# Decoder kernel start-up: presets split between GpSimd and Vector, earlier first loads and matmuls, separate step orders for the fill, steady and drain iterations

A Trainium2 kernel in raw Bass, reviewed for correctness before it was run.

## The reference

~~~python
import numpy as np
import jax
import jax.numpy as jnp
def _softmax(x, axis=-1):
    return jax.nn.softmax(x, axis=axis)
def _gelu(x):
    return jax.nn.gelu(x, approximate=True)
def _silu(x):
    return jax.nn.silu(x)
def _sigmoid(x):
    return jax.nn.sigmoid(x)
def _layernorm(x, axis=-1, eps=1e-05):
    m = jnp.mean(x, axis=axis, keepdims=True)
    v = jnp.var(x, axis=axis, keepdims=True)
    return (x - m) / jnp.sqrt(v + eps)
def _scatter_add(tgt, idx, src, axis=0):
    return tgt.at[idx].add(src)
def _segment_sum(src, seg, n):
    return jax.ops.segment_sum(src, seg, n)
kernel_name = 'mk_decoder_postln_d1_seqx_r4_4934c6'
def setup_inputs(seed: int=0):
    np.random.seed(seed)
    _w = jnp.asarray
    def _rec_inputs():
        import jax
        import jax.numpy as jnp
        _rk = jax.random.key(seed)
        x = -0.0002928 + 1 * jax.random.normal(jax.random.fold_in(_rk, 1), (8, 112, 256), jnp.float32)
        _lenS = 112 - jax.random.randint(jax.random.fold_in(_rk, 7), (8,), 0, max(1, 112 // 4) + 1, jnp.int32)
        _lenS2 = 375 - jax.random.randint(jax.random.fold_in(_rk, 8), (8,), 0, max(1, 375 // 4) + 1, jnp.int32)
        _ctx_1024P = jax.random.normal(jax.random.fold_in(_rk, 11), (8, 16, 256), jnp.float32)
        _ctx_1024c = jax.random.dirichlet(jax.random.fold_in(_rk, 511), 0.3 * jnp.ones((16,), jnp.float32), (8, 375))
        _ctx_1024t = jnp.einsum('bsk,bkd->bsd', _ctx_1024c, _ctx_1024P)
        _ctx_1024t = _ctx_1024t * jax.lax.rsqrt(jnp.mean(jnp.square(_ctx_1024t)) + 1e-12) * 0.953939
        ctx_1024 = -1.39393e-06 + 0.999914 * (_ctx_1024t + 0.3 * jax.random.normal(jax.random.fold_in(_rk, 611), (8, 375, 256), jnp.float32))
        _validS = jnp.arange(112)[None, :] < _lenS[:, None]
        _validS2 = jnp.arange(375)[None, :] < _lenS2[:, None]
        _causal = jnp.tril(jnp.ones((112, 112), dtype=bool))
        mask_Bx1x1xS2_ik0 = jnp.where(jnp.broadcast_to(_validS2[:, None, None, :], (8, 1, 1, 375)), 0, 1).astype(jnp.int32)
        return (x, ctx_1024, mask_Bx1x1xS2_ik0)
    x, ctx_1024, mask_Bx1x1xS2_ik0 = _rec_inputs()
    def _L0_attn_setup():
        import jax, jax.numpy as jnp
        import numpy as np
        import math
        D_MODEL = 256
        NHEAD = 16
        M = 64
        D_K = D_MODEL // NHEAD
        EPS = 1e-06
        def create_orf(key, d_k, m):
            k1, k2 = jax.random.split(key)
            n_blocks = math.ceil(m / d_k)
            blocks = jax.random.normal(k1, (n_blocks, d_k, d_k), dtype=jnp.float32)
            q, _ = jnp.linalg.qr(blocks)
            scale = jnp.linalg.norm(jax.random.normal(k2, (m, d_k), dtype=jnp.float32), axis=1)
            return scale[:, None] * q.reshape(-1, d_k)[:m]
        def feature_map(x, orf):
            m, d_k = orf.shape
            proj = x @ orf.T / d_k ** 0.25
            norm = jnp.sum(x * x, axis=-1, keepdims=True) / (2.0 * math.sqrt(d_k))
            return (jnp.exp(proj - norm) + EPS) / math.sqrt(m)
        key = jax.random.key(seed)
        ks = jax.random.split(key, 10)
        s = 1.0 / math.sqrt(D_MODEL)
        inp = {'x': jax.random.normal(ks[0], (4, 1024, D_MODEL), dtype=jnp.float32)}
        names = ['q', 'k', 'v', 'o']
        for i, n in enumerate(names):
            inp[f'W{n}'] = jax.random.uniform(ks[1 + 2 * i], (D_MODEL, D_MODEL), dtype=jnp.float32, minval=-s, maxval=s)
            inp[f'b{n}'] = jax.random.uniform(ks[2 + 2 * i], (D_MODEL,), dtype=jnp.float32, minval=-s, maxval=s)
        inp['orf'] = create_orf(ks[9], D_K, M)
        return inp
    _L0_attn_all = _L0_attn_setup()
    _L0_attn_in = {k: v for k, v in _L0_attn_all.items() if k in ('Wq', 'bq', 'Wk', 'bk', 'Wv', 'bv', 'Wo', 'bo', 'orf')}
    del _L0_attn_all
    def _L0_xattn_setup():
        import jax, jax.numpy as jnp
        import numpy as np
        D_MODEL = 256
        N_HEADS = 16
        D_V = D_MODEL // N_HEADS
        key = jax.random.key(seed)
        k1, k2, k3, k4, k5, k6 = jax.random.split(key, 6)
        N, L = (2, 512)
        return {'queries': jax.random.normal(k1, (N, L, D_MODEL), jnp.float32), 'keys': jax.random.normal(k2, (N, L, D_MODEL), jnp.float32), 'values': jax.random.normal(k3, (N, L, D_MODEL), jnp.float32), 'mask': jax.random.randint(k4, (N, 1, 1, L), 0, 2).astype(jnp.int32), 'fc_w': jax.random.normal(k5, (D_MODEL, D_MODEL), jnp.float32) / np.sqrt(D_MODEL).astype(np.float32), 'fc_b': jax.random.normal(k6, (D_MODEL,), jnp.float32) * 0.01}
    _L0_xattn_all = _L0_xattn_setup()
    _L0_xattn_in = {k: v for k, v in _L0_xattn_all.items() if k in ('fc_w', 'fc_b')}
    del _L0_xattn_all
    def _L0_ffn_setup():
        import jax, jax.numpy as jnp
        import numpy as np
        E = 8
        H = 256
        D = 256
        TOP_K = 2
        key = jax.random.key(seed)
        k0, k1, k2, k3 = jax.random.split(key, 4)
        x = jax.random.normal(k0, (1, 512, H), dtype=jnp.float32)
        router_w = jax.random.normal(k1, (E, H), dtype=jnp.float32) * (1.0 / np.sqrt(H))
        up_proj = jax.random.normal(k2, (E, H, 2 * D), dtype=jnp.float32) * (1.0 / np.sqrt(H))
        down_proj = jax.random.normal(k3, (E, D, H), dtype=jnp.float32) * (1.0 / np.sqrt(D))
        return {'x': x, 'router_w': router_w, 'up_proj': up_proj, 'down_proj': down_proj}
    _L0_ffn_all = _L0_ffn_setup()
    _L0_ffn_in = {k: v for k, v in _L0_ffn_all.items() if k in ('router_w', 'up_proj', 'down_proj')}
    del _L0_ffn_all
    return {'x': x, 'ctx_1024': ctx_1024, 'mask_Bx1x1xS2_ik0': mask_Bx1x1xS2_ik0, 'L0_attn_Wq': _L0_attn_in['Wq'], 'L0_attn_bq': _L0_attn_in['bq'], 'L0_attn_Wk': _L0_attn_in['Wk'], 'L0_attn_bk': _L0_attn_in['bk'], 'L0_attn_Wv': _L0_attn_in['Wv'], 'L0_attn_bv': _L0_attn_in['bv'], 'L0_attn_Wo': _L0_attn_in['Wo'], 'L0_attn_bo': _L0_attn_in['bo'], 'L0_attn_orf': _L0_attn_in['orf'], 'L0_xattn_fc_w': _L0_xattn_in['fc_w'], 'L0_xattn_fc_b': _L0_xattn_in['fc_b'], 'L0_ffn_router_w': _L0_ffn_in['router_w'], 'L0_ffn_up_proj': _L0_ffn_in['up_proj'], 'L0_ffn_down_proj': _L0_ffn_in['down_proj']}
def reference(x, ctx_1024, mask_Bx1x1xS2_ik0, L0_attn_Wq, L0_attn_bq, L0_attn_Wk, L0_attn_bk, L0_attn_Wv, L0_attn_bv, L0_attn_Wo, L0_attn_bo, L0_attn_orf, L0_xattn_fc_w, L0_xattn_fc_b, L0_ffn_router_w, L0_ffn_up_proj, L0_ffn_down_proj):
    import jax
    import jax.numpy as jnp
    def _L0_attn_ref(x, Wq, bq, Wk, bk, Wv, bv, Wo, bo, orf):
        import jax, jax.numpy as jnp
        import numpy as np
        import math
        D_MODEL = 256
        NHEAD = 16
        M = 64
        D_K = D_MODEL // NHEAD
        EPS = 1e-06
        def create_orf(key, d_k, m):
            k1, k2 = jax.random.split(key)
            n_blocks = math.ceil(m / d_k)
            blocks = jax.random.normal(k1, (n_blocks, d_k, d_k), dtype=jnp.float32)
            q, _ = jnp.linalg.qr(blocks)
            scale = jnp.linalg.norm(jax.random.normal(k2, (m, d_k), dtype=jnp.float32), axis=1)
            return scale[:, None] * q.reshape(-1, d_k)[:m]
        def feature_map(x, orf):
            m, d_k = orf.shape
            proj = x @ orf.T / d_k ** 0.25
            norm = jnp.sum(x * x, axis=-1, keepdims=True) / (2.0 * math.sqrt(d_k))
            return (jnp.exp(proj - norm) + EPS) / math.sqrt(m)
        B, L, D = x.shape
        H, dh = (NHEAD, D // NHEAD)
        def split(y):
            return y.reshape(B, L, H, dh).transpose(0, 2, 1, 3).reshape(B * H, L, dh)
        q = feature_map(split(x @ Wq.T + bq), orf)
        k = feature_map(split(x @ Wk.T + bk), orf)
        v = split(x @ Wv.T + bv)
        kv = jnp.einsum('nlm,nld->nmd', k, v)
        ksum = jnp.sum(k, axis=1)
        buf = jnp.concatenate([kv, ksum[..., None]], axis=-1)
        out = jnp.einsum('nlm,nmd->nld', q, buf)
        out = out[..., :-1] / out[..., -1:]
        out = out.reshape(B, H, L, dh).transpose(0, 2, 1, 3).reshape(B, L, D)
        return out @ Wo.T + bo
    def _L0_xattn_ref(queries, keys, values, mask, fc_w, fc_b):
        import jax, jax.numpy as jnp
        import numpy as np
        D_MODEL = 256
        N_HEADS = 16
        D_V = D_MODEL // N_HEADS
        N, Lq, _ = queries.shape
        Lk = keys.shape[1]
        q = queries.reshape(N, Lq, N_HEADS, D_V).transpose(0, 2, 1, 3)
        k = keys.reshape(N, Lk, N_HEADS, D_V)
        v = values.reshape(N, Lk, N_HEADS, D_V)
        energy = jnp.einsum('nhqd,nkhd->nhqk', q, k)
        energy = jnp.where(mask == 0, -jnp.inf, energy)
        attn = jax.nn.softmax(energy / jnp.sqrt(jnp.float32(D_MODEL)), axis=-1)
        out = jnp.einsum('nhqk,nkhd->nqhd', attn, v).reshape(N, Lq, N_HEADS * D_V)
        return out @ fc_w.T + fc_b
    def _L0_ffn_ref(x, router_w, up_proj, down_proj):
        import jax, jax.numpy as jnp
        import numpy as np
        E = 8
        H = 256
        D = 256
        TOP_K = 2
        B, T, _ = x.shape
        xt = x.reshape(-1, H)
        N = xt.shape[0]
        logits = jnp.einsum('nh,eh->ne', xt, router_w)
        probs = jax.nn.softmax(logits, axis=-1)
        scores, expert_idx = jax.lax.top_k(probs, TOP_K)
        scores = scores / jnp.sum(scores, axis=-1, keepdims=True)
        gate = jnp.zeros((N, E), dtype=xt.dtype).at[jnp.arange(N)[:, None], expert_idx].add(scores)
        h = jnp.einsum('nh,ehd->end', xt, up_proj)
        hidden = jax.nn.silu(h[..., :D]) * h[..., D:]
        out_e = jnp.einsum('end,edh->enh', hidden, down_proj)
        out = jnp.einsum('ne,enh->nh', gate, out_e)
        return out.reshape(B, T, H)
    x = _layernorm(x + _L0_attn_ref(x, L0_attn_Wq, L0_attn_bq, L0_attn_Wk, L0_attn_bk, L0_attn_Wv, L0_attn_bv, L0_attn_Wo, L0_attn_bo, L0_attn_orf), axis=-1)
    x = _layernorm(x + _L0_xattn_ref(x, ctx_1024, ctx_1024, mask_Bx1x1xS2_ik0, L0_xattn_fc_w, L0_xattn_fc_b), axis=-1)
    x = _layernorm(x + _L0_ffn_ref(x, L0_ffn_router_w, L0_ffn_up_proj, L0_ffn_down_proj), axis=-1)
    return x
_drawn_inputs = setup_inputs
def setup_inputs(seed=0):
    import zlib
    import numpy as np
    out = dict(_drawn_inputs(seed))
    spreads = {}
    factors = {'L0_attn_bq': 15.396, 'L0_attn_bk': 25.47}
    for name, (base, spread) in spreads.items():
        noise = np.random.default_rng([zlib.crc32(name.encode()), seed]).standard_normal(out[name].shape)
        drawn = base * np.exp(spread * noise) if base else spread * noise
        out[name] = jnp.asarray(drawn.astype(out[name].dtype))
    for name, factor in factors.items():
        out[name] = (out[name] * factor).astype(out[name].dtype)
    return out
~~~

## The kernel before

This version passed the check below.

Parts that the change does not touch are left out, as marked.

~~~python
from contextlib import ExitStack
import concourse.bass as bass
from concourse import mybir
F32 = mybir.dt.float32
F16 = mybir.dt.float16
I32 = mybir.dt.int32
U32 = mybir.dt.uint32
ACT = mybir.ActivationFunctionType
ALU = mybir.AluOpType
AX_X = mybir.AxisListType.X
B, T, D = 8, 112, 256
S2, CH = 375, 125
NC = S2 // CH
H, DH, M = 16, 16, 64
KT = D // 128
E, DE = 8, 256
PAIRS = H // 2
QUADS = H // 4
V1 = DH + 1
FEATURE_EPS = 1e-6
LN_EPS = 1e-5
SHIFT = 64.0
BIG = 60000.0
WSCALE = 64.0
EXPERTS = (["up_a0", "up_b0", "up_a1", "up_b1"]
           + [f"{s}{e - 2 * (s == 'down')}" for e in range(2, E) for s in ("up_a", "up_b", "down")]
           + ["gap", f"down{E - 2}", f"down{E - 1}", "finish", "store"])
MAIN = """
    B.max0 A.qk B.max1 C B.max2 C.route1 A.v B.max3 C A.k_features B.max4 C C.route2 B.max5 C A.q_features B.max6 C
    A.high0 B.max7 C B.shift C C A.kv B.unit0 B.unit1 C A.read B.unit2 B.unit3 C A.low0 A.normalize B.unit4 A.high1 B.unit5 C
    A.low1 A.turn B.unit6 B.unit7 C A.low2 B.unit8 A.output B.unit9 C A.low3 B.unit10 B.unit11 C A.apply B.gather C
    B.normalize C B.turn C A.pack B.output C C B.apply C C C B.turn_x C C B.logits C C C
"""
def order():
    experts = iter(EXPERTS)
    steps = [("C", next(experts)) if s == "C" else tuple(s.split(".")) for s in MAIN.split()]
    assert next(experts, None) is None
    return steps
ORDER = order()
LAG = {"A": 0, "B": 1, "C": 2}
class Count:
    def __init__(self, nc, ctx, name, per=1):
        self.sem = ctx.enter_context(nc.semaphore(name))
        self.per = per
        nc.sync.sem_inc(self.sem, 2 * self.per)
    def at(self, b, k=None):
        return b * self.per + (2 * self.per + (self.per if k is None else k))
    def back(self, b, depth=1):
        return b * self.per + (3 - depth) * self.per
class Landing:
    def __init__(self, nc, ctx, name, n=1):
        self.rise = 16 * n
        self.sem = [ctx.enter_context(nc.semaphore(f"{name}{p}")) for p in range(2)]
# ... lines 54 to 59 left out
def build(nc, x_rows, x_cols, ctx_cols, ctx_rows, mask, w_q, w_k, w_v, w_o, w_fc, b_qk, b_v, b_o, b_fc,
          orf_rows, w_router, w_experts, ident, picks, out):
    with ExitStack() as ctx:
        def sb(name, shape, dt=F32):
            return ctx.enter_context(nc.sbuf_tensor(name, shape, dt))
        def bank(name):
            return ctx.enter_context(nc.psum_tensor(name, [128, 512], F32))
        def sem(name):
            return ctx.enter_context(nc.semaphore(name))
# ... lines 69 to 74 left out
        EW = KT * 2 * DE + DE // 128 * D
        NX = 3
# ... lines 77 to 113 left out
        NP = 4
# ... lines 115 to 139 left out
        NH = 4
# ... lines 141 to 188 left out
        x2t_mm, x2h_ready, x2l_ready, lg_mm, lg_ready = count("x2t_mm"), count("x2h_ready"), count("x2l_ready"), count("lg_mm"), count("lg_ready")
        route = count("route", 8)
        ee_ready, gate_ready = count("ee_ready"), count("gate_ready")
        hd_high, hd_low = count("hd_high", E), count("hd_low", E)
        up_mm, th_ready, w1_ready, hd_ready = (count(n, E) for n in ("up_mm", "th_ready", "w1_ready", "hd_ready"))
        dn_mm, acc_ready = count("dn_mm", E), count("acc_ready", E)
        stc_ready, mvc_ready, rsc_ready = count("stc_ready"), count("mvc_ready"), count("rsc_ready", 2)
        y_ready = count("y_ready")
        waited = sem("waited")
        def hold(eng, sem_, value):
            eng.wait_ge(sem_, value)
            eng.sem_inc(waited, 1)
        PRESETS = 13
        block = ctx.enter_context(nc.Block())
        def iteration(steps, i, half, stages):
            for stage, step in ORDER:
                if step in EXPERTS and "W" in stages:
                    n = EXPERTS.index(step)
                    if ("W", "split") in steps and n % 6 == 1 and n // 6 < E // 2:
                        steps["W", "split"](i * (E // 2) + n // 6)
                elif stage in stages and (stage, step) in steps:
                    steps[stage, step](i - LAG[stage], (half - LAG[stage]) % 2)
        def pipeline(eng, steps):
            iteration(steps, 0, 0, "AW")
            iteration(steps, 1, 1, "ABW")
            with eng.Fori(2, B - 1, 2) as i:
                iteration(steps, i, 0, "ABC")
                iteration(steps, i + 1, 1, "ABC")
            iteration(steps, B, B % 2, "BC")
            iteration(steps, B + 1, (B + 1) % 2, "C")
        @block.sync
        def _(sp):
            def load_x(b, p):
                sp.wait_ge(xbo_ready.sem, xbo_ready.back(b, 2))
                sp.wait_ge(v_mm.sem, v_mm.back(b, 2))
                sp.dma_start(xc[:, p], x_cols[bass.ds(b, 1)].rearrange("o p k t -> (o p) k t")).then_inc(x_in.sem[p], 16)
                sp.dma_start(xr[0:T, p, :], x_rows[bass.ds(b, 1)].rearrange("o t d -> (o t) d")).then_inc(x_in.sem[p], 16)
            def load_context(b, p):
                sp.wait_ge(kp_low.sem, kp_low.back(b, 2))
                for r in range(3):
                    sp.dma_start(kc[32 * r:32 * r + 32, p], ctx_cols[bass.ds(b, 1)].rearrange("o r g s -> (o r) g s")).then_inc(ctx_in.sem[p], 16)
                sp.wait_ge(pv_mm.sem, pv_mm.back(b, 2))
                sp.dma_start(vx[:, p], ctx_rows[bass.ds(b, 1)].rearrange("o s c h v -> (o s) c h v")).then_inc(v_in.sem[p], 16)
                sp.wait_ge(s_mm.sem, s_mm.back(b, 2))
                sp.dma_start(kp[97:98, p], mask_h[0:1, bass.ds(b * S2, S2)].rearrange("o (u s) -> o u s", u=1).to_broadcast([1, PAIRS, S2])).then_inc(mrow_in.sem[p], 16)
            for dst, src, done in (
                    (wqk[:, 0], w_q, qk_weights_in), (wqk[:, 1], w_k, qk_weights_in), (bqk[:], b_qk, qk_weights_in),
                    (orf[:], orf_rows, qk_weights_in), (wv[:], w_v, v_weights_in), (bv[:], b_v, v_weights_in),
                    (idn[:], ident, consts_in), (pick[:], picks, consts_in), (mask_i[:], mask, mask_in)):
                if src is w_v:
                    sp.wait_ge(presets, 1)
                    load_x(0, 0)
                sp.dma_start(dst, src).then_inc(done, 16)
            sp.wait_ge(mask_ready, 1)
            sp.wait_ge(presets, PRESETS)
            load_context(0, 0)
            for dst, src in ((bo[0:T], b_o), (wo[:], w_o), (wr[:], w_router), (wfc[:], w_fc), (bfc[0:T], b_fc)):
                sp.dma_start(dst, src).then_inc(tail_weights_in, 16)
            for e in range(2):
                sp.dma_start(wex[:, e % NX], w_experts[:, e]).then_inc(experts_in[e], 16)
            load_x(1, 1)
            load_context(1, 1)
            for e in range(2, E):
                if e >= NX:
                    sp.wait_ge(low_weights, 1 + e - NX + 1)
                sp.dma_start(wex[:, e % NX], w_experts[:, e]).then_inc(experts_in[e], 16)
            with sp.Fori(2, B - 1, 2) as b:
                load_x(b, 0)
                load_context(b, 0)
                load_x(b + 1, 1)
                load_context(b + 1, 1)
            for b in (B - 2, B - 1):
                sp.wait_ge(y_out.sem[b % 2], y_out.at(b, b % 2))
        @block.tensor
        def _(pe):
            def a_qk(b, p):
                if isinstance(b, int) and b == 0:
                    pe.wait_ge(qk_weights_in, 4 * 16)
                pe.wait_ge(x_in.sem[p], x_in.at(b, p))
                pe.wait_ge(ra_ready.sem, ra_ready.back(b))
                for n in range(2):
                    for c in range(KT):
                        for k in range(KT):
                            mm = nc.tensor.matmul(pa[0][:, (n * KT + c) * T:(n * KT + c + 1) * T],
                                                  wqk[:, n, k, c * 128:c * 128 + 128], xc[:, p, k],
                                                  start=(k == 0), stop=(k == KT - 1))
                mm.then_inc(qk_mm.sem, 1)
            def a_v(b, p):
                if isinstance(b, int) and b == 0:
                    pe.wait_ge(v_weights_in, 2 * 16)
                pe.wait_ge(qp_ready.sem, qp_ready.back(b))
                for k in range(KT):
                    mm = nc.tensor.matmul(pa[1][0:T, 0:D], xc[:, p, k], wv[:, k], start=(k == 0), stop=(k == KT - 1))
                mm.then_inc(v_mm.sem, 1)
            def a_k_features(b, p):
                pe.wait_ge(squares.sem, squares.at(b))
                for i in range(2):
                    if i == 1:
                        pe.wait_ge(v_ready.sem, v_ready.at(b))
                    for t in (2 * i, 2 * i + 1):
                        mm = nc.tensor.matmul(pa[i][0:T, (t % 2) * 256:(t % 2) * 256 + 256], qk[:, 1, t], orf[:],
                                              start=True, stop=True)
                    mm.then_inc(kf_mm.sem, 1)
            def a_q_features(b, p):
                for u in range(2):
                    pe.wait_ge(kf_exp.sem, kf_exp.at(b, u + 1))
                    mm = nc.tensor.matmul(pa[u][:, 0:4 * T], orf[:, u * 128:u * 128 + 128],
                                          qk[:, 0].rearrange("p t n -> p (t n)"), start=True, stop=True)
                    mm.then_inc(qf_mm.sem, 1)
            def a_kv(b, p):
                pe.wait_ge(kf_ready.sem, kf_ready.at(b))
                pe.wait_ge(qf_exp.sem, qf_exp.at(b, 1))
                for h in range(H):
                    r, c = 64 * (h % 2), h * V1
                    mm = nc.tensor.matmul(pa[0][r:r + 64, c:c + V1], kf[0:T, h * M:(h + 1) * M], v1[:, h],
                                          start=True, stop=True)
                mm.then_inc(kv_mm.sem, 1)
            def a_read(b, p):
                pe.wait_ge(bd_ready.sem, bd_ready.at(b))
                pe.wait_ge(qf_ready.sem, qf_ready.at(b))
                for j in range(PAIRS):
                    r, c = 64 * (j % 2), j // 2
                    mm = nc.tensor.matmul(pa[1][r:r + 64, c * T:(c + 1) * T], bd[:, j], qf[:, j % 2, j // 2],
                                          start=True, stop=True)
                mm.then_inc(ao_mm.sem, 1)
            def a_normalize(b, p):
                if isinstance(b, int) and b == 0:
                    pe.wait_ge(consts_in, 2 * 16)
                pe.wait_ge(ao_ready.sem, ao_ready.at(b))
                for c in range(4):
                    mm = nc.tensor.transpose(pa[0][0:T, c * 128:c * 128 + 128], ao[:, c], idn[:])
                mm.then_inc(aot_mm.sem, 1)
            def a_turn(b, p):
                pe.wait_ge(an_ready.sem, an_ready.at(b))
                for k in range(KT):
                    mm = nc.tensor.transpose(pa[1][:, k * T:(k + 1) * T], an[:, k * 128:k * 128 + 128], idn[0:T, 0:T])
                mm.then_inc(ant_mm.sem, 1)
            def a_output(b, p):
                if isinstance(b, int) and b == 0:
                    pe.wait_ge(tail_weights_in, 5 * 16)
                pe.wait_ge(ant_ready.sem, ant_ready.at(b))
# ... lines 330 to 332 left out
            def a_pack(b, p):
                pe.wait_ge(qs_ready.sem, qs_ready.at(b))
                if isinstance(b, int) and b == 0:
                    pe.wait_ge(ident_ready, 1)
                dst = pa[1][:, 0:PAIRS * T // 2].bitcast(F16)
                for g in range(PAIRS):
                    mm = nc.tensor.transpose(dst[:, g * T:(g + 1) * T], qs[:, g], idh[0:T, 0:T])
                mm.then_inc(qp_mm.sem, 1)
            def b_max(n):
                def step(b, p):
                    if n == 0:
                        pe.wait_ge(qp_ready.sem, qp_ready.at(b))
# ... lines 345 to 373 left out
            def b_unit(u):
                def step(b, p):
                    q, c = u // NC, u % NC
                    if u < 2:
# ... lines 378 to 410 left out
            def b_logits(b, p):
# ... lines 412 to 420 left out
                mm.then_inc(lg_mm.sem, 1)
            def c_up(e, half):
                def step(b, p):
                    if half == 0:
                        if e == 0:
# ... lines 426 to 429 left out
                        else:
                            pe.wait_ge(hd_ready.sem, hd_ready.back(b))
                    for m in (2 * half, 2 * half + 1):
                        n = 0
                        for ws, xs in ((wex_l, x2h), (wex_h, x2l), (wex_h, x2h)):
                            for k in range(KT):
# ... lines 436 to 438 left out
                                n += 1
                    if half:
                        mm.then_inc(up_mm.sem, 1)
                return step
            def c_down(e):
                def step(b, p):
                    pe.wait_ge(hd_low.sem, hd_low.at(b, e + 1))
                    if e == 0:
                        pe.wait_ge(acc_ready.sem, acc_ready.back(b))
                    else:
                        pe.wait_ge(acc_ready.sem, acc_ready.at(b, e))
                    n = 0
                    for hs, ws in ((hd_l, wex_h), (hd_h, wex_l), (hd_h, wex_h)):
                        for k in range(2):
                            c = KT * 2 * DE + k * D
                            mm = nc.tensor.matmul(pd[0:T, 0:D], hs[:, e % NH, k * T:(k + 1) * T], ws[:, e, c:c + D],
                                                  start=(n == 0), stop=(n == 5))
                            n += 1
                    mm.then_inc(dn_mm.sem, 1)
                return step
            pe.wait_ge(presets, PRESETS)
            pe.wait_ge(vector_presets, 2)
            pipeline(pe, {
                ("A", "qk"): a_qk, ("A", "v"): a_v, ("A", "k_features"): a_k_features, ("A", "q_features"): a_q_features,
                ("A", "kv"): a_kv, ("A", "read"): a_read, ("A", "normalize"): a_normalize, ("A", "turn"): a_turn,
                ("A", "output"): a_output, ("A", "pack"): a_pack,
                ("B", "shift"): b_shift, ("B", "gather"): b_gather, ("B", "normalize"): b_normalize, ("B", "turn"): b_turn,
                ("B", "output"): b_output, ("B", "turn_x"): b_turn_x, ("B", "logits"): b_logits,
            } | {("B", f"max{n}"): b_max(n) for n in range(H // 2)} | {("B", f"unit{u}"): b_unit(u) for u in range(QUADS * NC)}
              | {("C", f"up_{'ab'[h]}{e}"): c_up(e, h) for e in range(E) for h in range(2)}
              | {("C", f"down{e}"): c_down(e) for e in range(E)})
        @block.scalar
        def _(act):
            def a_qk(b, p):
                act.wait_ge(qk_ready.sem, qk_ready.at(b))
                act.wait_ge(qf_mm.sem, qf_mm.back(b))
                nc.scalar.activation(qk[64:128].rearrange("p n t m -> p (n t m)"), qk[0:64].rearrange("p n t m -> p (n t m)"),
                                     ACT.Square).then_inc(squares.sem, 1)
            def a_high(n):
                def step(b, p):
                    act.wait_ge(ctx_in.sem[p], ctx_in.at(b, p))
                    act.wait_ge(s_mm.sem, s_mm.back(b, 2))
                    g = slice(4 * n, 4 * n + 4)
                    nc.scalar.copy(kp[0:96, p, g].rearrange("p g s -> p (g s)"),
                                   kc[:, p, g].rearrange("p g s -> p (g s)")).then_inc(kp_high.sem, 1)
                return step
            def a_k_features(b, p):
                for i in range(2):
# ... lines 487 to 496 left out
            def a_kv(b, p):
                act.wait_ge(kv_mm.sem, kv_mm.at(b))
                act.wait_ge(ao_mm.sem, ao_mm.back(b))
                kv = pa[0][:, 0:PAIRS * 2 * V1].rearrange("p (j d) -> p j d", d=2 * V1)
                nc.scalar.copy(bd[0:64, :, 0:V1], kv[0:64, :, 0:V1]).then_inc(bd_ready.sem, 1)
                nc.scalar.copy(bd[64:128, :, V1:2 * V1], kv[64:128, :, V1:2 * V1]).then_inc(bd_ready.sem, 1)
            def a_read(b, p):
                act.wait_ge(ao_mm.sem, ao_mm.at(b))
                act.wait_ge(aot_mm.sem, aot_mm.back(b))
                nc.scalar.copy(ao[:].rearrange("p c t -> p (c t)"), pa[1][:, 0:4 * T]).then_inc(ao_ready.sem, 1)
            def a_turn(b, p):
                act.wait_ge(ant_mm.sem, ant_mm.at(b))
                act.wait_ge(wo_mm.sem, wo_mm.back(b))
                nc.scalar.copy(ant[:].rearrange("p k t -> p (k t)"), pa[1][:, 0:KT * T]).then_inc(ant_ready.sem, 1)
            def b_shift(b, p):
                for n in range(2):
                    act.wait_ge(nmt_mm.sem, nmt_mm.at(b, n + 1))
                    src = psc[n][:, 0:8 * T // 2].bitcast(F16)
                    nc.scalar.copy(qp[96:97, p, 4 * n:4 * n + 4].rearrange("p g h t -> p (g h t)"),
                                   src[96:97, 0:8 * T]).then_inc(nmrow_ready.sem, 1)
            def b_unit(u):
                def step(b, p):
                    act.wait_ge(s_mm.sem, s_mm.at(b, u + 1))
                    if u >= NP:
# ... lines 521 to 526 left out
            def b_gather(b, p):
                act.wait_ge(pv_mm.sem, pv_mm.at(b))
                act.wait_ge(bot_mm.sem, bot_mm.back(b))
                nc.scalar.copy(bo2[:].rearrange("p c t -> p (c t)"), ppv[:, 0:4 * T]).then_inc(bo2_ready.sem, 1)
            def b_turn(b, p):
                act.wait_ge(bnt_mm.sem, bnt_mm.at(b))
                act.wait_ge(fc_mm.sem, fc_mm.back(b))
                nc.scalar.copy(bnt[:].rearrange("p k t -> p (k t)"), psc[1][:, 0:KT * T]).then_inc(bnt_ready.sem, 1)
            def b_turn_x(b, p):
                act.wait_ge(x2t_mm.sem, x2t_mm.at(b))
                act.wait_ge(up_mm.sem, up_mm.back(b, 2))
                nc.scalar.copy(x2h[:, p].rearrange("p k t -> p (k t)"), psc[1][:, 0:KT * T]).then_inc(x2h_ready.sem, 1)
            def c_route1(b, p):
                act.wait_ge(route.sem, route.at(b, 2))
                nc.scalar.activation(ee[:], m8[:, 0:2], ACT.Exp, bias=nm0[:, 0:1]).then_inc(ee_ready.sem, 1)
            def tanh(b, p, e):
                act.wait_ge(up_mm.sem, up_mm.at(b, e + 1))
                if e >= 2:
                    act.wait_ge(w1_ready.sem, w1_ready.at(b, e - 1))
                else:
                    act.wait_ge(w1_ready.sem, w1_ready.back(b))
                nc.scalar.activation(th[:, e % 2], pu[e % 2][:, 0:2 * T], ACT.Tanh, scale=0.5 / WSCALE).then_inc(th_ready.sem, 1)
            def high(b, p, e):
                act.wait_ge(hd_ready.sem, hd_ready.at(b, e + 1))
                if e >= NH:
                    act.wait_ge(dn_mm.sem, dn_mm.at(b, e - NH + 1))
                else:
                    act.wait_ge(dn_mm.sem, dn_mm.back(b))
                nc.scalar.copy(hd_h[:, e % NH], hd[:, e % 2]).then_inc(hd_high.sem, 1)
            def c_step(*parts):
                def step(b, p):
                    for part, e in parts:
                        part(b, p, e)
                return step
            def c_store(b, p):
                act.wait_ge(y_ready.sem, y_ready.at(b))
                act.dma_start(out[bass.ds(b, 1)].rearrange("o t d -> (o t) d"), yo[:, p]).then_inc(y_out.sem[p], 16)
            def w_split(e):
                if e == 0:
                    act.wait_ge(tail_weights_in, 5 * 16)
                    nc.scalar.mul(wr_h[:].rearrange("p k e -> p (k e)"), wr[:].rearrange("p k e -> p (k e)"),
                                  WSCALE).then_inc(high_weights, 1)
                act.wait_ge(experts_in[e], 16)
                nc.scalar.mul(wex_h[:, e], wex[:, e % NX], WSCALE).then_inc(high_weights, 1)
            act.wait_ge(presets, PRESETS)
            pipeline(act, {
                ("A", "qk"): a_qk, ("A", "high0"): a_high(0), ("A", "high1"): a_high(1), ("A", "k_features"): a_k_features,
                ("A", "q_features"): a_q_features, ("A", "kv"): a_kv, ("A", "read"): a_read, ("A", "turn"): a_turn,
                ("B", "shift"): b_shift, ("B", "gather"): b_gather, ("B", "turn"): b_turn, ("B", "turn_x"): b_turn_x,
                ("C", "route1"): c_route1, ("W", "split"): w_split, ("C", "store"): c_store,
            } | {("B", f"unit{u}"): b_unit(u) for u in range(QUADS * NC)}
              | {("C", "up_b0"): c_step((tanh, 0)), ("C", "up_b1"): c_step((tanh, 1), (high, 0)), ("C", "gap"): c_step((high, E - 1))}
              | {("C", f"up_b{e}"): c_step((tanh, e)) for e in range(2, E)} | {("C", "up_b2"): c_step((high, 1), (tanh, 2))}
              | {("C", f"up_a{e}"): c_step((high, e - 1)) for e in range(3, E)})
        @block.vector
        def _(dve):
            def statistics(b, src, stats, mean_var, st, mv):
                nc.vector.bn_stats(stats[:], src).then_inc(st.sem, 1)
                hold(dve, st.sem, st.at(b))
                nc.vector.bn_aggr(mean_var[0:T], stats[:]).then_inc(mv.sem, 1)
            def normalized(b, src, mean_var, rs, rsr, dst, done):
                dve.wait_ge(rsr.sem, rsr.at(b))
                nc.vector.tensor_scalar(dst, src, mean_var[0:T, 0:1], rs[0:T, 1:2], ALU.subtract, ALU.mult).then_inc(done.sem, 1)
            def a_qk(b, p):
                dve.wait_ge(qk_mm.sem, qk_mm.at(b))
                dve.wait_ge(qf_mm.sem, qf_mm.back(b))
                dst = qk[0:64].rearrange("p n (c w) t -> p (n c) w t", w=2)
                for w in range(2):
                    rows = slice(64 * w, 64 * w + 64)
                    nc.vector.tensor_tensor(dst[:, :, w], pa[0][rows, 0:4 * T].rearrange("p (c t) -> p c t", c=4),
                                            bqk[rows].rearrange("p n c -> p (n c)").unsqueeze(2).to_broadcast([64, 4, T]),
                                            ALU.add).then_inc(qk_ready.sem, 1)
            def a_v(b, p):
                if isinstance(b, int) and b == 0:
                    dve.wait_ge(v_weights_in, 2 * 16)
                dve.wait_ge(v_mm.sem, v_mm.at(b))
                dve.wait_ge(kv_mm.sem, kv_mm.back(b))
                nc.vector.tensor_tensor(v1[:, :, 0:DH], pa[1][0:T, 0:D].rearrange("p (h d) -> p h d", h=H),
                                        bv[:].rearrange("p (h d) -> p h d", h=H), ALU.add).then_inc(v_ready.sem, 1)
            def a_low(n):
                def step(b, p):
                    dve.wait_ge(kp_high.sem, kp_high.at(b, n // 2 + 1))
                    g = slice(2 * n, 2 * n + 2)
# ... lines 610 to 612 left out
            def a_normalize(b, p):
                dve.wait_ge(aot_mm.sem, aot_mm.at(b))
                sums = pa[0][0:T, 0:512].rearrange("p (j r) -> p j r", j=PAIRS)[:, :, 0:2 * V1].rearrange(
                    "p j (h d) -> p j h d", h=2)
                nc.vector.reciprocal(rda[:].rearrange("p (j h) -> p j h", h=2), sums[:, :, :, DH]).then_inc(rda_ready.sem, 1)
                dve.wait_ge(rda_ready.sem, rda_ready.at(b))
                dve.wait_ge(ant_mm.sem, ant_mm.back(b))
# ... lines 620 to 629 left out
            def a_apply(b, p):
# ... lines 631 to 637 left out
                dve.wait_ge(qs_ready.sem, qs_ready.at(b, 1))
                nc.vector.tensor_tensor(qs[:, :, 32:64], x1_v, qs[:, :, 0:32], ALU.subtract).then_inc(qs_ready.sem, 1)
            def a_pack(b, p):
                dve.wait_ge(qp_mm.sem, qp_mm.at(b))
                dve.wait_ge(s_mm.sem, s_mm.back(b, 2))
                src = pa[1][:, 0:PAIRS * T // 2].bitcast(F16).rearrange("p (g t) -> p g t", g=PAIRS)
                for h in range(2):
                    nc.vector.tensor_scalar(qp[:, p, :, h], src, pick[:, h:h + 1], None, ALU.mult).then_inc(qp_ready.sem, 1)
            def b_max(n):
                def step(b, p):
                    for h in (2 * n, 2 * n + 1):
                        dve.wait_ge(max_mm.sem, max_mm.at(b, h + 1))
# ... lines 650 to 653 left out
            def b_shift(b, p):
                dve.wait_ge(max_ready.sem, max_ready.at(b))
                dve.wait_ge(nmt_mm.sem, nmt_mm.back(b))
                nc.vector.tensor_scalar(nm[:], mx[:], -1.0 / SHIFT, None, ALU.mult).then_inc(nm_ready.sem, 1)
            def b_normalize(b, p):
                dve.wait_ge(bot_mm.sem, bot_mm.at(b))
                sums = psc[0][0:T, 0:512].rearrange("p (h r) -> p h r", h=H)
                nc.vector.reciprocal(rdb[:].unsqueeze(2), sums[:, :, DH:V1]).then_inc(rdb_ready.sem, 1)
                dve.wait_ge(rdb_ready.sem, rdb_ready.at(b))
                dve.wait_ge(bnt_mm.sem, bnt_mm.back(b))
                nc.vector.tensor_tensor(bn[:].rearrange("p (h d) -> p h d", h=H), sums[:, :, 0:DH],
                                        rdb[:].unsqueeze(2).to_broadcast([T, H, DH]), ALU.mult).then_inc(bn_ready.sem, 1)
            def b_output(b, p):
                dve.wait_ge(fc_mm.sem, fc_mm.at(b))
# ... lines 668 to 678 left out
            def b_logits(b, p):
                dve.wait_ge(lg_mm.sem, lg_mm.at(b))
                dve.wait_ge(route.sem, route.back(b))
                nc.vector.tensor_scalar(lg[:], psc[0][0:T, 0:E], 1.0 / WSCALE, None, ALU.mult).then_inc(lg_ready.sem, 1)
            def c_route1(b, p):
                hold(dve, lg_ready.sem, lg_ready.at(b))
                nc.vector.max(m8[:], lg[:]).then_inc(route.sem, 1)
                dve.wait_ge(route.sem, route.at(b, 1))
                nc.vector.tensor_scalar(nm0[:], m8[:, 0:1], -1.0, None, ALU.mult).then_inc(route.sem, 1)
                nc.vector.max_index(i8[:], m8[:], lg[:]).then_inc(route.sem, 1)
                dve.wait_ge(route.sem, route.at(b, 3))
# ... lines 690 to 715 left out
            def hidden(b, p, e):
# ... lines 717 to 724 left out
                if e >= 2:
                    dve.wait_ge(hd_low.sem, hd_low.at(b, e - 1))
                else:
                    dve.wait_ge(hd_low.sem, hd_low.back(b))
                nc.vector.scalar_tensor_tensor(out=hd[:, e % 2], in0=w1[:, e % 2], scalar=1.0 / WSCALE ** 2,
                                               in1=pu[e % 2][:, 2 * T:4 * T], op0=ALU.mult, op1=ALU.mult).then_inc(hd_ready.sem, 1)
            def c_step(*parts):
                def step(b, p):
                    for part, e in parts:
                        part(b, p, e)
                return step
            def c_finish(b, p):
                gated(b, p, E - 1)
                dve.wait_ge(acc_ready.sem, acc_ready.at(b))
                statistics(b, acc[:, (E - 1) % 2], stc, mvc, stc_ready, mvc_ready)
            def c_store(b, p):
                dve.wait_ge(y_out.sem[p], y_out.back(b, p))
                normalized(b, acc[:, (E - 1) % 2], mvc, rsc, rsc_ready, yo[:, p], y_ready)
            def w_split(e):
                if e == 0:
                    dve.wait_ge(high_weights, 1)
                    nc.vector.scalar_tensor_tensor(out=wr_l[:].rearrange("p k e -> p (k e)"), in0=wr[:].rearrange("p k e -> p (k e)"),
                                                   scalar=WSCALE, in1=wr_h[:].rearrange("p k e -> p (k e)"),
                                                   op0=ALU.mult, op1=ALU.subtract).then_inc(low_weights, 1)
                dve.wait_ge(high_weights, e + 2)
                nc.vector.scalar_tensor_tensor(out=wex_l[:, e], in0=wex[:, e % NX], scalar=WSCALE, in1=wex_h[:, e],
                                               op0=ALU.mult, op1=ALU.subtract).then_inc(low_weights, 1)
            dve.wait_ge(mask_in, 16)
            nc.vector.tensor_scalar(mask_h[:], mask_i[:], 0.0, -BIG, ALU.is_equal, ALU.mult).then_inc(mask_ready, 1)
            nc.vector.memset(ppv[:], 0.0).then_inc(vector_presets, 1)
            nc.vector.memset(v1[:, :, DH:V1], 1.0).then_inc(vector_presets, 1)
            dve.wait_ge(consts_in, 2 * 16)
            nc.vector.tensor_copy(idh[:], idn[:]).then_inc(ident_ready, 1)
            dve.wait_ge(presets, PRESETS)
            dve.wait_ge(qk_weights_in, 4 * 16)
            pipeline(dve, {
                ("A", "qk"): a_qk, ("A", "v"): a_v, ("A", "normalize"): a_normalize, ("A", "output"): a_output,
                ("A", "apply"): a_apply, ("A", "pack"): a_pack,
                ("B", "shift"): b_shift, ("B", "normalize"): b_normalize, ("B", "output"): b_output, ("B", "apply"): b_apply,
                ("B", "turn_x"): b_turn_x, ("B", "logits"): b_logits, ("W", "split"): w_split,
                ("C", "route1"): c_route1, ("C", "route2"): c_route2, ("C", "finish"): c_finish, ("C", "store"): c_store,
            } | {("A", f"low{n}"): a_low(n) for n in range(4)} | {("B", f"max{n}"): b_max(n) for n in range(H // 2)}
              | {("C", "up_a1"): c_step((hidden, 0)), ("C", "up_a2"): c_step((hidden, 1)), ("C", "gap"): c_step((gated, E - 3)),
                 ("C", f"down{E - 1}"): c_step((gated, E - 2))}
              | {("C", f"down{e - 2}"): c_step((hidden, e)) for e in range(2, E)}
              | {("C", f"up_a{e + 3}"): c_step((gated, e)) for e in range(E - 3)})
        @block.gpsimd
        def _(pool):
            def inverse_root(b, mv, mean_var, rs, rsr):
                hold(pool, mv.sem, mv.at(b))
                nc.gpsimd.tensor_scalar(rs[:, 0:1], mean_var[:, 1:2], LN_EPS, 1.0, ALU.add, ALU.mult).then_inc(rsr.sem, 1)
                pool.wait_ge(rsr.sem, rsr.at(b, 1))
                nc.gpsimd.tensor_tensor(rs[:, 1:2], rs[:, 0:1], pick[:, 2 + E:3 + E], ALU.pow).then_inc(rsr.sem, 1)
            def a_k_features(b, p):
                for i in range(2):
# ... lines 780 to 786 left out
            def a_kv(b, p):
                pool.wait_ge(x_in.sem[p], x_in.at(b, p))
                pool.wait_ge(ra_ready.sem, ra_ready.back(b))
                if isinstance(b, int) and b == 0:
                    pool.wait_ge(tail_weights_in, 5 * 16)
                nc.gpsimd.tensor_tensor(xbo[:], xr[:, p], bo[:], ALU.add).then_inc(xbo_ready.sem, 1)
            def a_output(b, p):
                inverse_root(b, mva_ready, mva, rsa, rsa_ready)
# ... lines 795 to 800 left out
            def low(e):
                def step(b, p):
                    pool.wait_ge(hd_high.sem, hd_high.at(b, e + 1))
                    if e >= NH:
                        pool.wait_ge(dn_mm.sem, dn_mm.at(b, e - NH + 1))
                    else:
                        pool.wait_ge(dn_mm.sem, dn_mm.back(b))
                    nc.gpsimd.tensor_tensor(hd_l[:, e % NH], hd[:, e % 2], hd_h[:, e % NH], ALU.subtract).then_inc(hd_low.sem, 1)
                return step
            def c_finish(b, p):
                inverse_root(b, mvc_ready, mvc, rsc, rsc_ready)
            for n, (ap, value) in enumerate((
                    (xr[96:128], 0.0), (kf[96:128], 0.0), (bo[96:128], 0.0), (bfc[96:128], 0.0), (x1[96:128], 0.0),
                    (mva[:], 1.0), (mvb[:], 1.0), (mvc[:], 1.0), (bd[:], 0.0), (qs[:, :, 96:128], 0.0),
                    (kp[96:128], 0.0), (qs[:, :, 97:98], BIG), (kp[96:97], SHIFT))):
                if n:
                    pool.wait_ge(presets, n)
                nc.gpsimd.memset(ap, value).then_inc(presets, 1)
            pool.wait_ge(presets, PRESETS)
            pool.wait_ge(consts_in, 2 * 16)
            pipeline(pool, {
                ("A", "k_features"): a_k_features, ("A", "q_features"): a_q_features, ("A", "kv"): a_kv,
                ("A", "output"): a_output, ("B", "shift"): b_shift, ("B", "output"): b_output, ("C", "finish"): c_finish,
                ("C", "up_b1"): low(0), ("C", "up_b2"): low(1), ("C", "gap"): low(E - 1),
            } | {("C", f"up_a{e + 1}"): low(e) for e in range(2, E - 1)})
def kernel(**inputs):
    import numpy as np
# ... lines 828 to 833 left out
    def every_token(v):
        return np.broadcast_to(v, (T, D))
    orf_rows = np.zeros((128, 4, M), np.float32)
    for h in range(4):
        orf_rows[h * DH:(h + 1) * DH, h] = f["L0_attn_orf"].T
        orf_rows[64 + h * DH:64 + (h + 1) * DH, h] = -0.25
    picks = np.zeros((128, 2 + E + 1), np.float32)
    for p in range(128):
        picks[p, 0] = p >= 96 or p % 32 < DH
        picks[p, 1] = p >= 96 or p % 32 >= DH
    picks[:, 2:2 + E] = np.arange(E)
# ... lines 845 to 867 left out
    for name, a in arrays.items():
        a = np.ascontiguousarray(a)
        feeds[f"in_{name}"] = a
        args[name] = nc.dram_tensor(f"in_{name}", a.shape, mybir.dt.from_np(a.dtype), kind="ExternalInput").ap()
    args["out"] = nc.dram_tensor("out", (B, T, D), F32, kind="ExternalOutput").ap()
# ... lines 873 to 876 left out
~~~

## The change

The change shortens the start and the end of the three-stage pipeline. The `kp` presets move from GpSimd to Vector and the `idh` copy moves to Scalar. The first `xc` load is issued right after `w_q`, and TensorE waits for presets only at the first steps that read them. The single filtered order becomes `FIRST`, `SECOND`, `MAIN`, `DRAIN` and `LAST`, so the fill and drain iterations run a sequence suited to the stages they hold.

~~~diff
--- before.py
+++ after.py
@@ -24,20 +24,37 @@
 WSCALE = 64.0
 EXPERTS = (["up_a0", "up_b0", "up_a1", "up_b1"]
            + [f"{s}{e - 2 * (s == 'down')}" for e in range(2, E) for s in ("up_a", "up_b", "down")]
            + ["gap", f"down{E - 2}", f"down{E - 1}", "finish", "store"])
+FIRST = """
+    A.qk A.v A.k_features W A.q_features W A.kv A.read W A.normalize A.turn A.output A.apply A.high0 A.low0 A.high1
+    A.low1 A.pack A.low2 A.low3 W
+"""
+SECOND = """
+    B.max0 A.qk B.max1 B.max2 A.v B.max3 A.k_features B.max4 B.max5 A.q_features B.max6
+    A.high0 B.max7 W B.shift A.kv B.unit0 B.unit1 A.read B.unit2 B.unit3 A.low0 A.normalize B.unit4 A.high1 B.unit5
+    A.low1 A.turn B.unit6 B.unit7 W A.low2 B.unit8 A.output B.unit9 A.low3 B.unit10 B.unit11 A.apply B.gather
+    B.normalize W B.turn A.pack B.output W B.apply B.turn_x B.logits
+"""
 MAIN = """
     B.max0 A.qk B.max1 C B.max2 C.route1 A.v B.max3 C A.k_features B.max4 C C.route2 B.max5 C A.q_features B.max6 C
     A.high0 B.max7 C B.shift C C A.kv B.unit0 B.unit1 C A.read B.unit2 B.unit3 C A.low0 A.normalize B.unit4 A.high1 B.unit5 C
     A.low1 A.turn B.unit6 B.unit7 C A.low2 B.unit8 A.output B.unit9 C A.low3 B.unit10 B.unit11 C A.apply B.gather C
     B.normalize C B.turn C A.pack B.output C C B.apply C C C B.turn_x C C B.logits C C C
 """
-def order():
-    experts = iter(EXPERTS)
-    steps = [("C", next(experts)) if s == "C" else tuple(s.split(".")) for s in MAIN.split()]
-    assert next(experts, None) is None
+DRAIN = """
+    B.max0 B.max1 C B.max2 C.route1 B.max3 C B.max4 C C.route2 B.max5 C B.max6 C
+    B.max7 C B.shift C C B.unit0 B.unit1 C B.unit2 B.unit3 C B.unit4 B.unit5 C
+    B.unit6 B.unit7 C B.unit8 B.unit9 C B.unit10 B.unit11 C B.gather C
+    B.normalize C B.turn C B.output C C B.apply C C C B.turn_x C C B.logits C C C
+"""
+LAST = "C.route1 C.route2" + " C" * len(EXPERTS)
+def order(text):
+    experts, splits = iter(EXPERTS), iter(range(E))
+    steps = [("C", next(experts)) if s == "C" else ("W", next(splits)) if s == "W" else tuple(s.split("."))
+             for s in text.split()]
+    assert ("C", "gap") not in steps or next(experts, None) is None
     return steps
-ORDER = order()
 LAG = {"A": 0, "B": 1, "C": 2}
 class Count:
     def __init__(self, nc, ctx, name, per=1):
         self.sem = ctx.enter_context(nc.semaphore(name))
@@ -197,26 +214,24 @@
         waited = sem("waited")
         def hold(eng, sem_, value):
             eng.wait_ge(sem_, value)
             eng.sem_inc(waited, 1)
-        PRESETS = 13
+        PRESETS, VECTOR_PRESETS = 11, 4
         block = ctx.enter_context(nc.Block())
-        def iteration(steps, i, half, stages):
-            for stage, step in ORDER:
-                if step in EXPERTS and "W" in stages:
-                    n = EXPERTS.index(step)
-                    if ("W", "split") in steps and n % 6 == 1 and n // 6 < E // 2:
-                        steps["W", "split"](i * (E // 2) + n // 6)
-                elif stage in stages and (stage, step) in steps:
+        def iteration(steps, text, i, half):
+            for stage, step in order(text):
+                if stage == "W" and ("W", "split") in steps:
+                    steps["W", "split"](i * (E // 2) + step)
+                elif (stage, step) in steps:
                     steps[stage, step](i - LAG[stage], (half - LAG[stage]) % 2)
         def pipeline(eng, steps):
-            iteration(steps, 0, 0, "AW")
-            iteration(steps, 1, 1, "ABW")
+            iteration(steps, FIRST, 0, 0)
+            iteration(steps, SECOND, 1, 1)
             with eng.Fori(2, B - 1, 2) as i:
-                iteration(steps, i, 0, "ABC")
-                iteration(steps, i + 1, 1, "ABC")
-            iteration(steps, B, B % 2, "BC")
-            iteration(steps, B + 1, (B + 1) % 2, "C")
+                iteration(steps, MAIN, i, 0)
+                iteration(steps, MAIN, i + 1, 1)
+            iteration(steps, DRAIN, B, B % 2)
+            iteration(steps, LAST, B + 1, (B + 1) % 2)
         @block.sync
         def _(sp):
             def load_x(b, p):
                 sp.wait_ge(xbo_ready.sem, xbo_ready.back(b, 2))
@@ -230,18 +245,19 @@
                 sp.wait_ge(pv_mm.sem, pv_mm.back(b, 2))
                 sp.dma_start(vx[:, p], ctx_rows[bass.ds(b, 1)].rearrange("o s c h v -> (o s) c h v")).then_inc(v_in.sem[p], 16)
                 sp.wait_ge(s_mm.sem, s_mm.back(b, 2))
                 sp.dma_start(kp[97:98, p], mask_h[0:1, bass.ds(b * S2, S2)].rearrange("o (u s) -> o u s", u=1).to_broadcast([1, PAIRS, S2])).then_inc(mrow_in.sem[p], 16)
+            sp.dma_start(wqk[:, 0], w_q).then_inc(qk_weights_in, 16)
+            sp.dma_start(xc[:, 0], x_cols[0]).then_inc(x_in.sem[0], 16)
             for dst, src, done in (
-                    (wqk[:, 0], w_q, qk_weights_in), (wqk[:, 1], w_k, qk_weights_in), (bqk[:], b_qk, qk_weights_in),
-                    (orf[:], orf_rows, qk_weights_in), (wv[:], w_v, v_weights_in), (bv[:], b_v, v_weights_in),
-                    (idn[:], ident, consts_in), (pick[:], picks, consts_in), (mask_i[:], mask, mask_in)):
-                if src is w_v:
-                    sp.wait_ge(presets, 1)
-                    load_x(0, 0)
+                    (wqk[:, 1], w_k, qk_weights_in), (bqk[:], b_qk, qk_weights_in), (orf[:], orf_rows, qk_weights_in),
+                    (wv[:], w_v, v_weights_in), (bv[:], b_v, v_weights_in), (mask_i[:], mask, mask_in),
+                    (idn[:], ident, consts_in), (pick[:], picks, consts_in)):
                 sp.dma_start(dst, src).then_inc(done, 16)
+            sp.wait_ge(presets, 1)
+            sp.dma_start(xr[0:T, 0, :], x_rows[0]).then_inc(x_in.sem[0], 16)
             sp.wait_ge(mask_ready, 1)
-            sp.wait_ge(presets, PRESETS)
+            sp.wait_ge(vector_presets, VECTOR_PRESETS)
             load_context(0, 0)
             for dst, src in ((bo[0:T], b_o), (wo[:], w_o), (wr[:], w_router), (wfc[:], w_fc), (bfc[0:T], b_fc)):
                 sp.dma_start(dst, src).then_inc(tail_weights_in, 16)
             for e in range(2):
@@ -295,16 +311,20 @@
                     mm = nc.tensor.matmul(pa[u][:, 0:4 * T], orf[:, u * 128:u * 128 + 128],
                                           qk[:, 0].rearrange("p t n -> p (t n)"), start=True, stop=True)
                     mm.then_inc(qf_mm.sem, 1)
             def a_kv(b, p):
+                if isinstance(b, int) and b == 0:
+                    pe.wait_ge(vector_presets, VECTOR_PRESETS)
                 pe.wait_ge(kf_ready.sem, kf_ready.at(b))
                 pe.wait_ge(qf_exp.sem, qf_exp.at(b, 1))
                 for h in range(H):
                     r, c = 64 * (h % 2), h * V1
                     mm = nc.tensor.matmul(pa[0][r:r + 64, c:c + V1], kf[0:T, h * M:(h + 1) * M], v1[:, h],
                                           start=True, stop=True)
                 mm.then_inc(kv_mm.sem, 1)
             def a_read(b, p):
+                if isinstance(b, int) and b == 0:
+                    pe.wait_ge(presets, PRESETS)
                 pe.wait_ge(bd_ready.sem, bd_ready.at(b))
                 pe.wait_ge(qf_ready.sem, qf_ready.at(b))
                 for j in range(PAIRS):
                     r, c = 64 * (j % 2), j // 2
@@ -455,10 +475,8 @@
                                                   start=(n == 0), stop=(n == 5))
                             n += 1
                     mm.then_inc(dn_mm.sem, 1)
                 return step
-            pe.wait_ge(presets, PRESETS)
-            pe.wait_ge(vector_presets, 2)
             pipeline(pe, {
                 ("A", "qk"): a_qk, ("A", "v"): a_v, ("A", "k_features"): a_k_features, ("A", "q_features"): a_q_features,
                 ("A", "kv"): a_kv, ("A", "read"): a_read, ("A", "normalize"): a_normalize, ("A", "turn"): a_turn,
                 ("A", "output"): a_output, ("A", "pack"): a_pack,
@@ -568,8 +586,10 @@
                                   WSCALE).then_inc(high_weights, 1)
                 act.wait_ge(experts_in[e], 16)
                 nc.scalar.mul(wex_h[:, e], wex[:, e % NX], WSCALE).then_inc(high_weights, 1)
             act.wait_ge(presets, PRESETS)
+            act.wait_ge(consts_in, 2 * 16)
+            nc.scalar.copy(idh[:], idn[:]).then_inc(ident_ready, 1)
             pipeline(act, {
                 ("A", "qk"): a_qk, ("A", "high0"): a_high(0), ("A", "high1"): a_high(1), ("A", "k_features"): a_k_features,
                 ("A", "q_features"): a_q_features, ("A", "kv"): a_kv, ("A", "read"): a_read, ("A", "turn"): a_turn,
                 ("B", "shift"): b_shift, ("B", "gather"): b_gather, ("B", "turn"): b_turn, ("B", "turn_x"): b_turn_x,
@@ -748,15 +768,17 @@
                                                    op0=ALU.mult, op1=ALU.subtract).then_inc(low_weights, 1)
                 dve.wait_ge(high_weights, e + 2)
                 nc.vector.scalar_tensor_tensor(out=wex_l[:, e], in0=wex[:, e % NX], scalar=WSCALE, in1=wex_h[:, e],
                                                op0=ALU.mult, op1=ALU.subtract).then_inc(low_weights, 1)
+            nc.vector.memset(kp[96:128], 0.0).then_inc(vector_presets, 1)
+            dve.wait_ge(vector_presets, 1)
+            nc.vector.memset(kp[96:97], SHIFT).then_inc(vector_presets, 1)
+            nc.vector.memset(ppv[:], 0.0).then_inc(vector_presets, 1)
+            nc.vector.memset(v1[:, :, DH:V1], 1.0).then_inc(vector_presets, 1)
             dve.wait_ge(mask_in, 16)
             nc.vector.tensor_scalar(mask_h[:], mask_i[:], 0.0, -BIG, ALU.is_equal, ALU.mult).then_inc(mask_ready, 1)
-            nc.vector.memset(ppv[:], 0.0).then_inc(vector_presets, 1)
-            nc.vector.memset(v1[:, :, DH:V1], 1.0).then_inc(vector_presets, 1)
+            dve.wait_ge(presets, PRESETS)
             dve.wait_ge(consts_in, 2 * 16)
-            nc.vector.tensor_copy(idh[:], idn[:]).then_inc(ident_ready, 1)
-            dve.wait_ge(presets, PRESETS)
             dve.wait_ge(qk_weights_in, 4 * 16)
             pipeline(dve, {
                 ("A", "qk"): a_qk, ("A", "v"): a_v, ("A", "normalize"): a_normalize, ("A", "output"): a_output,
                 ("A", "apply"): a_apply, ("A", "pack"): a_pack,
@@ -811,9 +833,9 @@
                 inverse_root(b, mvc_ready, mvc, rsc, rsc_ready)
             for n, (ap, value) in enumerate((
                     (xr[96:128], 0.0), (kf[96:128], 0.0), (bo[96:128], 0.0), (bfc[96:128], 0.0), (x1[96:128], 0.0),
                     (mva[:], 1.0), (mvb[:], 1.0), (mvc[:], 1.0), (bd[:], 0.0), (qs[:, :, 96:128], 0.0),
-                    (kp[96:128], 0.0), (qs[:, :, 97:98], BIG), (kp[96:97], SHIFT))):
+                    (qs[:, :, 97:98], BIG))):
                 if n:
                     pool.wait_ge(presets, n)
                 nc.gpsimd.memset(ap, value).then_inc(presets, 1)
             pool.wait_ge(presets, PRESETS)
~~~

## The check

The check is the build for the chip, then a run in the instruction-level simulator with its race detector on. The run must end, and the outputs must be finite and agree with the reference within bounds. The ways it can end:

A. it passes
B. a data race: two accesses to the same memory (SBUF, PSUM or DRAM) that nothing orders, a PSUM bank conflict among them
C. a semaphore race: a wait that different increments can meet, or an increment or clear that is not ordered with a wait and can change what the wait sees
D. deadlock or hang: instructions wait on each other for ever, whether the build finds the cycle, the simulator stops, or the run times out
E. NaN or inf turns up in an output or on the way
F. wrong values: finite, but they differ from the reference by more than the check allows
G. a read of memory that was never written or still holds another tile's data, or an access out of bounds
H. the build refuses the kernel: no space, an operand or instruction that the hardware rules do not allow, or a check of the builder such as low-precision accumulation
I. the chip stops the program with an error

## The review, before the run

**Step orders.** `MAIN` and `DRAIN` each hold 27 `C` tokens, and `EXPERTS` has 4 + 18 + 5 = 27 names. `FIRST` and `SECOND` hold four `W` each, so splits 0..3 and 4..7 run once. `DRAIN` is `MAIN` without stage A. `LAST` puts both route steps before `up_a0`; routing needs only `lg_ready` and its own chain, so no cycle appears.

**Weight splits.** Sync waits for `low_weights` ≥ e − 1 before it loads expert e ≥ 3. Expert 3 needs 2, which split 0 gives. Expert 7 needs 6, which split 4 gives, and split 4 comes before split 7 in `SECOND`. Split 7 still precedes `B.turn_x` on Vector, so ordering carried by `x2l_ready` survives.

**Preset counts.** The GpSimd list now has 11 entries and `PRESETS` is 11. Vector increments `vector_presets` four times, and the second `kp` memset waits for the first. No wait asks for an unreachable count.

**TensorE without its opening waits.** `a_qk`, `a_v` and the two feature steps read `wqk`, `xc`, `wv`, `orf` and `qk`, and none of these has a preset. `v1` is covered by the `vector_presets` wait in `a_kv`. `bd` is covered by the `presets` wait in `a_read`. `kf` is also ordered through its producers, which run after `presets`. `idh` is now written by Scalar after `consts_in`, and `a_pack` waits for `ident_ready`. These are safe.

**`kp`.** Row 97 is loaded after `sp.wait_ge(vector_presets, VECTOR_PRESETS)`, which covers both `kp` memsets. Scalar's high copy touches rows 0..95 only. Safe.

**`xr` and `x_in`.** `sp.wait_ge(presets, 1)` precedes the `xr[0:T, 0, :]` load, and the `xr[96:128]` memset is the first preset. Two increments of 16 still reach `x_in.sem[0]`. Safe.

**`bo` and `bfc`.** This is the place that deserves the least trust. GpSimd runs `(bo[96:128], 0.0)` as the third preset and `(bfc[96:128], 0.0)` as the fourth. Sync loads `(bo[0:T], b_o)` and `(bfc[0:T], b_fc)` with T = 112, so both pairs of writes overlap on partitions 96..111.

The old code had `sp.wait_ge(presets, PRESETS)` in front of `load_context(0, 0)`. It protected `kp`, and it also ordered these two loads after their memsets. The new line waits on `vector_presets` instead.

Sync's remaining waits before those loads are these:
- `presets` ≥ 1 proves only the `xr` memset.
- `mask_ready` comes from a Vector instruction placed before `dve.wait_ge(presets, PRESETS)`, so it carries no GpSimd progress.
- `vector_presets` ≥ 4 covers Vector's own memsets only.
- The `back(0, 2)` waits inside `load_context` are already met by the initial `sem_inc` of 2·per.

No chain leads from presets 3 and 4 to Sync. The Trainium skill's "Trainium Architecture — The Big Picture" says that engines synchronise only through semaphores, so these write pairs are unordered. By time the memsets probably finish first, because Sync also waits for two long `kp` memsets of 2·8·375 elements per partition. The values would then be right, but a race detector that follows semaphores should still report the pair. Later readers wait for `tail_weights_in`, which orders the load before the read and does nothing for the memset against the load.

**Second doubt.** `FIRST` places `A.low2 A.low3` after `A.pack`, while in `MAIN` every low step precedes the pack. If `b_max` relied on `qp_ready` alone, the first batch could read `kp` while Vector still writes it. The rest of `b_max` is not shown, and `kp_low` exists as a count, so a per-step wait is plausible. A failure here would also be a race.

**Numerics.** Formulas and dtypes are unchanged. The `idh` copy holds only 0 and 1, so moving it to Scalar is exact.

Chances: A 8%, B 84%, C 2%, D 2%, E 1%, F 1%, G 1%, H 1%, I 0%.

Forecast: B

## The result

The version failed with a data race.

~~~text
RaceCondition: Single-core race (core 0)
WRITE(bo) without proper synchronization with prior op WRITE(bo) which is Pool instruction #7, but this WRITE is only synchronized with Pool instructions through #5. The current op is SDMA packets on HWDGE queue of SP (qSPDynamicHW) engines 0,1,2,3,4,5,6,7,8,9,10,11,12,13,14,15 (#16 on engine 0).
Prior Instruction I-4235 :  PL Memset wait:S[presets]>=2 out=[dt.float32@bo_set+24576:[[256, 32], [1, 256]]] mode=Const constant=0  update:S[presets]++1
Current Instruction I-157 :  SP DMACopy out=[dt.float32@bo_set:[[256, 112], [1, 256]]] in=[dt.float32@in_b_o_set:[[256, 112], [1, 256]]] queue=qSPDynamicHW mode=Copy oob_is_err=True cce_op=AluOpType.bypass single_packet=False ant_dge_precooked=True  update:S[tail_weights_in]+=16
~~~

## The repair

A later version passed the same check. Against the failing version:

~~~diff
--- before.py
+++ after.py
@@ -250,18 +250,19 @@
             sp.dma_start(xc[:, 0], x_cols[0]).then_inc(x_in.sem[0], 16)
             for dst, src, done in (
                     (wqk[:, 1], w_k, qk_weights_in), (bqk[:], b_qk, qk_weights_in), (orf[:], orf_rows, qk_weights_in),
                     (wv[:], w_v, v_weights_in), (bv[:], b_v, v_weights_in), (mask_i[:], mask, mask_in),
                     (idn[:], ident, consts_in), (pick[:], picks, consts_in)):
                 sp.dma_start(dst, src).then_inc(done, 16)
             sp.wait_ge(presets, 1)
             sp.dma_start(xr[0:T, 0, :], x_rows[0]).then_inc(x_in.sem[0], 16)
             sp.wait_ge(mask_ready, 1)
+            sp.wait_ge(presets, PRESETS)
             sp.wait_ge(vector_presets, VECTOR_PRESETS)
             load_context(0, 0)
             for dst, src in ((bo[0:T], b_o), (wo[:], w_o), (wr[:], w_router), (wfc[:], w_fc), (bfc[0:T], b_fc)):
                 sp.dma_start(dst, src).then_inc(tail_weights_in, 16)
             for e in range(2):
                 sp.dma_start(wex[:, e % NX], w_experts[:, e]).then_inc(experts_in[e], 16)
             load_x(1, 1)
             load_context(1, 1)
             for e in range(2, E):
~~~

## Why

**The lines.** The change replaced one wait in the Sync block. In front of `load_context(0, 0)` the old code had `sp.wait_ge(presets, PRESETS)`; the new code has `sp.wait_ge(vector_presets, VECTOR_PRESETS)`. The swap follows the two `kp` memsets, which moved from GpSimd to Vector.

The old wait also protected the loads after it. The loop that follows `load_context(0, 0)` issues `(bo[0:T], b_o)` and `(bfc[0:T], b_fc)`. GpSimd still runs `(bo[96:128], 0.0)` and `(bfc[96:128], 0.0)` in its preset list. With T = 112, a load and its memset share partitions 96..111.

**The tool's message.** The prior write is `PL Memset wait:S[presets]>=2` at `bo_set+24576`. The offset is 96 · 256, so this is the third entry of the list, n = 2, on 32 rows. The current write is the `SP DMACopy` into `bo` over 112 rows from offset 0. The overlap is 16 rows.

The memset carries its wait inside itself, and each preset takes one Pool number. If `bo` is #7, then `kf` is #6 and `xr` is #5. "Only synchronized with Pool instructions through #5" then matches `sp.wait_ge(presets, 1)`, which proves only the `xr` memset. This numbering is inferred from the message.

**Why nothing else orders the pair.**
- `mask_ready` is raised by a Vector instruction that stands before `dve.wait_ge(presets, PRESETS)`, so it carries no news of GpSimd.
- `vector_presets` counts four Vector memsets.
- The `back(0, 2)` waits in `load_context` are met by the initial `sem_inc` of 2·per.

Sync could therefore issue the `bo` load with GpSimd proven only through its first memset.

**The repair.** One line was added, `sp.wait_ge(presets, PRESETS)`, ahead of the `vector_presets` wait. Each preset increments `presets`, and each after the first waits for the one before, so a value of 11 means that all eleven memsets have completed. The `bo` load is then issued after its memset has completed. That is a real order between the two writes, so the line cures the fault and does more than silence the check.

The same line covers `bfc`, the fourth preset. The tool did not report that pair. It has the same structure and a higher preset number, and the printed output holds only the one report, on `bo`.

The wait is wider than these two loads need, because `presets` ≥ 4 already proves both memsets. Whether that narrower wait passes was not run.

**What has nothing to do with it.** The `vector_presets` wait stays; it orders the load of `kp` row 97 after the Vector memsets. The new step orders, the `idh` copy on Scalar, the earlier `xc` load and the later TensorE waits are all unchanged by the repair, and the repaired version passed. In particular, `A.low2 A.low3` after `A.pack` in `FIRST` raised no report there.

**Not settled.** No run shows whether the values would have been wrong in the failing version, since the race detector reported first.

## On a chip

The missing order is real on a chip as well: the Trainium skill's "Trainium Architecture — The Big Picture" says that engines run in parallel and synchronise only through semaphores. If the memset landed after the load, rows 96..111 of `bo` would be zero and those tokens would lose the output bias, without any error. By the code's order this is unlikely, because Sync also waits for two Vector memsets of about 6000 elements per partition while GpSimd has only three short ones to finish; no chip run is shown.

## The review in hindsight

The forecast was right, and the review named the buffer the tool reported. The deciding step was to ask what the removed wait had ordered besides the buffer it stood next to: "It protected `kp`, and it also ordered these two loads after their memsets." It then listed every wait that Sync still passes before the loads and showed that only `presets` ≥ 1 says anything about GpSimd, which agrees with the tool's "through #5".

The second doubt, about `A.low2 A.low3` after `A.pack`, did not turn out to be a fault: the repaired version keeps `FIRST` as it is and passed. The review left that point open because the rest of `b_max` is not printed, and it did not let it decide the letter.

## What to carry to other kernels

When a wait is removed, moved or swapped for another semaphore, list every later instruction on that queue, not only the next one, and ask which of them relied on it. A wait on a queue holds back everything issued after it on that queue until the awaited count is reached, and instructions on other engines may rely on that order through later semaphores. Where a memset pads the tail of a buffer from a 32-aligned partition and a load fills the head, compute the overlap: here 96..127 against 0..111 share 16 rows, and the pair needs an explicit order. A likely order in time does not satisfy a race detector that follows semaphores.
